# A change to a kernel

A Trainium2 kernel in raw Bass. Each change is traced through the code before it is run; then its result is given, and at the end why.

## The inputs

From the reference program:

~~~python
kernel_name = 'mk_early_fusion_d1_tok_img512_r4_da2184'
~~~

The reference program's inputs, by name, type and shape:

~~~text
x: float32 [16, 3, 224, 224]
txt: float32 [16, 128, 128]
L0_tok_W: float32 [128, 2352]
L0_tok_b: float32 [128]
L0_tok_class_token: float32 [1, 128]
L0_tok_pos_embed: float32 [65, 128]
L0_attn_Wqk: float32 [128, 256]
L0_attn_bqk: float32 [256]
L0_attn_lepe_w: float32 [128, 1, 3]
L0_attn_lepe_b: float32 [128]
L0_ffn_gate_w: float32 [8, 128]
L0_ffn_biases: float32 [8]
L0_ffn_w1: float32 [8, 128, 256]
L0_ffn_w3: float32 [8, 128, 256]
L0_ffn_w2: float32 [8, 256, 128]
L0_ffn_sw1: float32 [128, 256]
L0_ffn_sw3: float32 [128, 256]
L0_ffn_sw2: float32 [256, 128]
~~~

## The kernel

This version passes the check below. Parts that the changes do not touch are left out, as marked.

~~~python
import numpy as np
import concourse.bass as bass
from concourse import mybir
from contextlib import ExitStack
F32 = mybir.dt.float32
F32R = mybir.dt.float32r
BF16 = mybir.dt.bfloat16
I32 = mybir.dt.int32
U32 = mybir.dt.uint32
ALU = mybir.AluOpType
ACT = mybir.ActivationFunctionType
AX = mybir.AxisListType
P = 128
B, CH, IMG, GRID = 16, 3, 224, 8
PATCH = IMG // GRID
IN_D = CH * PATCH * PATCH
KB = IN_D // P
KR = IN_D - KB * P
D = 128
NP_, NT = GRID * GRID, 128
SEQ = 1 + NP_ + NT
NTOK = B * SEQ
H, HD = 8, 16
G = B // 2
LN_EPS, Z_EPS = 1e-5, 1e-6
E, HID = 8, 256
J = 3 * G + 1
CLS = J - 1
NID = J * P
CAP = 3328
TILES = (2 * NTOK - E) // P + E
# ... lines 32 to 45 left out
C_IOTA = C_ONES + E
C_HALF = C_IOTA + TILES
C_SPLIT = C_HALF + 6
C_VALID = C_SPLIT + 4
NCONST = C_VALID + 1
# ... lines 51 to 59 left out
    for half, at in enumerate((1 + np.arange(P) // 2, 1 + NP_ + np.arange(P))):
# ... lines 61 to 78 left out
def build(nc, patches, txt, w_tok, cls, pos, wqk, bqk, small, gate_b,
# ... lines 80 to 83 left out
    with ctx:
# ... lines 85 to 88 left out
        def sem(name):
            return ctx.enter_context(nc.semaphore(name))
        def sems(name, n):
            return [sem(f"{name}{i}") for i in range(n)]
        cst = sb("cst", [P, NCONST])
# ... lines 94 to 101 left out
        wqk_sb = sb("wqk_sb", [P, 2 * D])
# ... lines 103 to 106 left out
        bq = sb("bq", [4, 2 * D], BF16)
        gateb_sb = sb("gateb_sb", [P, E])
        tri_b = sb("tri_b", [P, P], BF16)
        ones_b = sb("ones_b", [P, P], BF16)
        base_b = sb("base_b", [1, 4, E], BF16)
        cosx = sb("cosx", [P, 3, 2 * D])
        sinx = sb("sinx", [P, 3, 2 * D])
        w13 = sb("w13", [P, E, 2 * HID])
        w2_sb = sb("w2_sb", [P, E, 2, D])
        sw13 = sb("sw13", [P, 2 * HID])
        sw2_sb = sb("sw2_sb", [P, 2, D])
# ... lines 118 to 120 left out
        hrow = sb("hrow", [P, J, D])
        st1, st2 = sb("st1", [P, J, 6]), sb("st2", [P, J, 6])
        mv1, mv2 = sb("mv1", [P, J, 2]), sb("mv2", [P, J, 2])
        lv1, lv2 = sb("lv1", [P, J]), sb("lv2", [P, J])
        rs1, rs2 = sb("rs1", [P, J]), sb("rs2", [P, J])
        nm1, nm2 = sb("nm1", [P, J]), sb("nm2", [P, J])
        xrow = [sb(f"xrow{i}", [P, 3, D]) for i in range(2)]
        xm = [sb(f"xm{i}", [P, 2, D]) for i in range(2)]
        xT = [sb(f"xT{i}", [P, 2 * SEQ]) for i in range(2)]
        att = sb("att", [P, 5, 3, 2 * D])
        ex, ft, cc, ss, rr = (att[:, i, :, :] for i in range(5))
        qq = sb("qq", [P, 2, SEQ, 2])
# ... lines 133 to 136 left out
        zl, zr = sb("zl", [P, 2 * SEQ]), sb("zr", [P, 2 * SEQ])
        ot = sb("ot", [P, 2 * SEQ])
        hl = [sb(f"hl{i}", [P, 2 * SEQ]) for i in range(2)]
# ... lines 140 to 145 left out
        kc = sb("kc", [P, 1])
        kv_c = sb("kv_c", [P, D])
        bank = [pb(f"bank{i}") for i in range(8)]
        GATE_AT, PLACE_AT, TOTAL_AT = 400, 440, 480
# ... lines 150 to 179 left out
        sh_s = [sb(f"sh_s{m}", [P, 3 * P]) for m in range(2)]
        sh_h = [sb(f"sh_h{m}", [P, 3 * P]) for m in range(2)]
# ... lines 182 to 192 left out
        YC = 6
        CHUNKS = [(a, min(a + YC, J)) for a in range(0, J, YC)]
# ... lines 195 to 201 stand in the diff
        cls_dve, cls_act, cls_pe = sem("cls_dve"), sem("cls_act"), sem("cls_pe")
        C_STAT, C_NM, C_FT, C_KVC = 1, 2, 3, 4
        C_LV, C_RS, C_ROW, C_COL, C_EX, C_SET = 1, 2, 3, 6, 7, 10
        C_ROWT, C_QK, C_QKT, C_KV = 1, 2, 3, 4
# ... lines 206 to 215 stand in the diff
        den_done, num_done, zl_done, zr_done, ot_done = (
            sem(n) for n in ("den_done", "num_done", "zl_done", "zr_done", "ot_done"))
        lc_done, tap_done, hl_done, s_done = sem("lc_done"), sem("tap_done"), sem("hl_done"), sem("s_done")
        sr_done, h2_done = sem("sr_done"), sem("h2_done")
        bs2, st2_done, lv2_done, rs2_done, nm2_done, x2_done = (
            sem(n) for n in ("bs2", "st2_done", "lv2_done", "rs2_done", "nm2_done", "x2_done"))
# ... lines 222 to 226 left out
        sh_up, sh_act, sh_mul, sh_down, sh_add = (
            sem(n) for n in ("sh_up", "sh_act", "sh_mul", "sh_down", "sh_add"))
# ... lines 229 to 237 left out
        def after(eng, s, value):
            if not isinstance(value, int) or value > 0:
                eng.wait_ge(s, value)
        def tiles_of(g):
            return list(range(3 * g, 3 * g + 3)) + ([CLS] if g == G - 1 else [])
        def rows_of(j):
# ... lines 244 to 253 stand in the diff
        def slot(u, back):
            return (u - back) % SLOTS
# ... lines 256 to 273 left out
        def out_views(c):
# ... lines 275 to 281 left out
            return views + [(o[1:1 + NP_, :, g, :], hrow[:, 3 * g, :]) for g in range(g0, g1)]
        @block.sync
        def _(sp):
# ... lines 285 to 305 stand in the diff
            for e in range(E):
                row = sp.value_load(tab_p[0:1, e:e + 1], min_val=0, max_val=E * CAP - P)
                sp.dma_start(xs_dram[bass.ds(row, P), :], pad[:]).then_inc(padded, 16)
            sp.wait_ge(scattered, 16 * 2 * J)
            sp.wait_ge(padded, 16 * (E + 1))
# ... lines 311 to 326 left out
            for c, (a, b) in enumerate(CHUNKS):
                rows = rows_of(a)
# ... lines 329 to 338 left out
        def _(act):
            A = nc.scalar.activation
            act.dma_start(cls_in[:, 0, :], cls[:, :].broadcast_to([B, D])).then_inc(s_cls, 16)
            act.dma_start(cls_in[:, 1, :], pos[0:1, :].broadcast_to([B, D])).then_inc(s_cls, 16)
            act.dma_start(cst[:], consts[:, :]).then_inc(s_cst, 16)
            act.dma_start(wqk_sb[:], wqk[:, :]).then_inc(s_wqk, 16)
            act.dma_start(bq_in[:], bqk[:, :].broadcast_to([4, 2 * D])).then_inc(s_bq, 16)
            act.dma_start(posb[:], pos[1:1 + P, :]).then_inc(s_pos, 16)
            act.dma_start(hrow[:, 1:3, :], txt[0:2].rearrange("b t d -> t b d")).then_inc(txt_loaded[0], 16)
            act.dma_start(cols[:], small[:, :]).then_inc(s_cols, 16)
# ... lines 349 to 359 stand in the diff
                nc.scalar.copy(x2T[:, 3 * P * g:3 * P * g + 3 * P], bank[6][:, 0:3 * P]).then_inc(x2T_done, 1)
            def columns1(g):
                act.wait_ge(xt_turned, g + 1)
                after(act, hl_done, g - 1)
                nc.scalar.copy(xT[g % 2][:, 2:2 * SEQ], bank[2][:, 0:2 * (SEQ - 1)]).then_inc(xT_done, 1)
            def scores(g):
# ... lines 366 to 375 stand in the diff
                act.wait_ge(xT_done, g + 1)
                after(act, s_done, g - 1)
                A(hl[g % 2][:], xT[g % 2][:], ACT.Identity, bias=cols[:, 3:4], scale=cols[:, 1:2]).then_inc(lc_done, 1)
            def queries(g):
                act.wait_ge(qT_done, g + 1)
                after(act, num_done, g)
# ... lines 382 to 411 stand in the diff
            def norm2(g):
                act.wait_ge(nm2_done, g + 1)
                for j in range(3 * g, 3 * g + 3):
                    last = A(xd[:, j, :, 0:D], hrow[:, j, :].rearrange("p (o d) -> p o d", o=1).broadcast_to([P, 2, D]),
                             ACT.Identity, bias=nm2[:, j:j + 1], scale=rs2[:, j:j + 1])
                last.then_inc(x2_done, 1)
# ... lines 418 to 422 left out
            A(xcls[:], hrow[0:B, CLS, :], ACT.Identity, bias=nm1[0:B, CLS:J], scale=rs1[0:B, CLS:J]).then_inc(cls_act, 1)
            act.wait_ge(cls_pe, C_ROWT)
            nc.scalar.copy(xclsT[:], bank[6][:, 0:B]).then_inc(cls_act, 1)
            for i in range(2):
# ... lines 427 to 471 stand in the diff
                last = A(lv2[0:rows, at], mv2[0:rows, at, 1], ACT.Ln, bias=LN_EPS)
            last.then_inc(lv2_done, 1)
            act.wait_ge(lv2_done, G)
            for rows, at in last_tiles:
# ... lines 476 to 507 stand in the diff
                at, q = slot(u, 0), u % 2
                act.wait_ge(up_done[at], turns(n, u, 0))
                after(act, hm_done[slot(u, 2)], turns(n, u, 2))
                A(hs[q][:], bank[2 + q][:, 0:HID], ACT.Silu).then_inc(silu_done[at], 1)
# ... lines 512 to 537 left out
            for c, (a, b) in enumerate(CHUNKS):
                rows = rows_of(a)
# ... lines 540 to 548 left out
        def _(pool):
# ... lines 550 to 566 left out
            for g in range(G):
# ... lines 568 to 571 left out
                for j in tiles_of(g):
                    rows = rows_of(j)
# ... lines 574 to 592 left out
        def _(dve):
# ... lines 594 to 599 left out
            def tile_stats(st, mv, tiles, s, seen):
                for j in tiles:
                    V.bn_stats(st[0:rows_of(j), j, :], hrow[0:rows_of(j), j, :]).then_inc(s, 1)
                seen[0] += len(tiles)
                dve.wait_ge(s, seen[0])
                for j in tiles:
                    last = V.bn_aggr(mv[0:rows_of(j), j, :], st[0:rows_of(j), j, :])
                return last
            seen1, seen2 = [0], [0]
            def less_mean(nm, mv, rs, rows, at):
# ... lines 610 to 617 stand in the diff
            def patch_stats(g):
                dve.wait_ge(hp_done, g + 1)
# ... lines 620 to 664 stand in the diff
            def attended(g):
                dve.wait_ge(zr_done, g + 1)
                dve.wait_ge(num_done, g + 1)
                V.tensor_tensor(ot[:], bank[4][:, 0:2 * SEQ], zr[:], ALU.mult).then_inc(ot_done, 1)
# ... lines 669 to 680 left out
            def choices(g):
# ... lines 682 to 700 left out
                first = 0 if g > 0 else 1
# ... lines 702 to 733 left out
            V.scalar_tensor_tensor(out=bq[:], in0=bq_h[:, 2, :], scalar=split[:, 2:3], in1=bq_sel[:, 1, :],
                                   op0=ALU.mult, op1=ALU.add).then_inc(bq_done, 1)
            V.tensor_copy(tri_b[:], cst[:, C_TRI:C_TRI + P]).then_inc(small_set, 1)
            V.tensor_copy(base_b[:], cst[0:1, C_BASE:C_BASE + E].rearrange("p (o e) -> p o e", o=1)
                          .broadcast_to([1, 4, E])).then_inc(small_set, 1)
            text_stats(0)
# ... lines 740 to 751 stand in the diff
            dve.wait_ge(cls_dve, C_KVC)
# ... lines 753 to 790 stand in the diff
                    V.tensor_tensor(hrow[:, 3 * c:3 * c + 3, :], bank[3][:, 0:3 * D].rearrange("p (t d) -> p t d", t=3),
                                    hrow[:, 3 * c:3 * c + 3, :], ALU.add).then_inc(sh_add, 1)
                else:
                    V.tensor_tensor(hrow[0:B, CLS, :], bank[3][0:B, 0:D], hrow[0:B, CLS, :], ALU.add).then_inc(sh_add, 1)
            def remainder_w13(e):
# ... lines 796 to 804 stand in the diff
            dve.wait_ge(h2_done, G + 1)
            tile_stats(st2, mv2, [CLS], bs2, seen2).then_inc(st2_done, 1)
            positions(G - 2)
            dve.wait_ge(rs2_done, G)
            dve.wait_ge(st2_done, G + 1)
# ... lines 810 to 813 left out
            for j in tiles_of(G - 1):
                rows = rows_of(j)
# ... lines 816 to 831 stand in the diff
            def every_tile(ap):
                return ap.rearrange("p (o e) -> p o e", o=1).broadcast_to([P, TILES, E])
            iota = cst[:, C_IOTA:C_IOTA + TILES]
# ... lines 835 to 838 left out
            then(V.tensor_tensor_scan(te[:], cst[:, C_ONES:C_ONES + E], tf[:], 0.0, ALU.mult, ALU.add))
# ... lines 840 to 846 stand in the diff
            then(V.tensor_scalar(t_r[:, 0, :], t_e[:], float(CAP), None, ALU.mult))
            then(V.scalar_tensor_tensor(out=t_r[:, 1, :], in0=t_s[:], scalar=float(P), in1=t_r[:, 0, :],
                                        op0=ALU.mult, op1=ALU.add))
# ... lines 850 to 853 left out
            then(V.tensor_tensor(tn[:], n_e[:], cst[:, C_BASE:C_BASE + E], ALU.add))
            V.tensor_copy(tab_p[:], tn[:]).then_inc(tab_done, 1)
            shared_add(4)
# ... lines 857 to 875 stand in the diff
            dve.reg_mov(sent_reg, 0)
# ... lines 877 to 914 left out
            for c, (a, b) in enumerate(CHUNKS):
                rows = rows_of(a)
# ... lines 917 to 924 left out
                V.tensor_tensor(hrow[0:rows, a:b, :], hrow[0:rows, a:b, :], y_rows[0:rows, 1, a:b, :], ALU.add
                                ).then_inc(fin_done, 1)
# ... lines 927 to 934 stand in the diff
                for k in range(first, min(end, KB)):
                    if g == 0 and k in FIRST_AT:
                        pe.wait_ge(first_loaded[FIRST_AT[k]], 32)
                    M(bank[7][:, 0:D], xp[p][:, k, :], wt[:, k, :], start=(k == 0), stop=False)
                if end > KB:
                    if g == 0:
                        pe.wait_ge(s_wtok, 32)
# ... lines 942 to 962 stand in the diff
                T(bank[3][:, 0:P], s_all[:, g, 2:2 + P], ident)
# ... lines 964 to 969 left out
            def feature_rows(ps, src):
                T(ps[:, 0:P], src[:, 0, 0:D], ident)
# ... lines 972 to 991 stand in the diff
                             start=False, stop=(b == 1))
                last.then_inc(kv_done, 1)
            def attend(g):
# ... lines 995 to 1000 stand in the diff
                pe.wait_ge(qrc_done, g + 1)
                for b in range(2):
                    last = M(of_batch(bank[4][:, 0:2 * SEQ], b), kvm[:, b, :], qq[:, 1, :, b], start=True, stop=True)
                last.then_inc(num_done, 1)
            def turn_second(g):
                pe.wait_ge(x2_done, g + 1)
                after(pe, pr_done, g)
                for t, j in enumerate(tiles_of(g)):
                    rows = rows_of(j)
                    last = T(bank[6][:, P * t:P * t + rows], xd[0:rows, j, 0, 0:D], ident[0:rows, 0:rows])
                last.then_inc(x2_turned, 1)
            def gate(g):
                pe.wait_ge(x2T_done, g + 1)
                for t, j in enumerate(tiles_of(g)):
                    rows = rows_of(j)
                    last = M(bank[6][0:rows, GATE_AT + E * t:GATE_AT + E * t + E], x2T[:, P * j:P * j + rows], gate_sb,
                             start=True, stop=True)
                last.then_inc(gate_done, 1)
            def place(g):
                n = len(tiles_of(g))
                pe.wait_ge(both_done, g + 1)
                ps = bank[6][:, PLACE_AT:PLACE_AT + n * E]
# ... lines 1023 to 1029 left out
                if g == G - 1:
                    last = M(bank[6][:, TOTAL_AT:TOTAL_AT + E], ones_b[:], total[:], start=True, stop=True)
                last.then_inc(place_done, 1)
# ... lines 1033 to 1046 stand in the diff
            last.then_inc(cls_pe, 1)
# ... lines 1048 to 1079 stand in the diff
            def shared_down(c):
                n = shared_cols(c)[1]
                after(pe, sh_add, c)
                if c == 0:
                    pe.wait_ge(h2_done, G + 1)
                pe.wait_ge(sh_mul, 2 * c + 2)
                for t in range(max(n // P, 1)):
                    rows = min(n, P)
                    for m in range(2):
# ... lines 1089 to 1110 stand in the diff
            shared_down(SH - 1)
            pe.wait_ge(sh_add, SH)
# ... lines 1113 to 1132 left out
            def up(n, u):
                at, q = slot(u, 2), u % 2
                first = expert_at(u, 2)
# ... lines 1136 to 1147 left out
            def down(n, u):
                at, q = slot(u, 4), u % 2
                w = w2_sb[:].rearrange("p e k d -> p (e k d)")
                first = expert_at(u, 4)
# ... lines 1152 to 1205 left out
~~~

## The check

Each version is built for the chip and then run in the instruction-level simulator with its race detector on. The run must end, and the outputs must be finite and agree with the reference within bounds. A version can fail by a data race, a semaphore race, a deadlock, NaN or inf, wrong values, a read of memory that it has not written, or a refusal by the build. The simulator fills memory that was never written with NaN and refuses most reads of bytes that still belong to an earlier tile. The race detector takes semaphore waits and drains, with what follows from them, as order. Queue order serves between TensorE's matmuls and transposes, except in the row-tile case below; on another engine it does not order a compute instruction's write after an earlier compute instruction's read, whatever the distance. It also counts as data races, when nothing orders them, two engines on one PSUM bank and 32-partition quadrant, reads included; two matmuls from different row tiles of one tiling mode into one bank and quadrant; and two Pool instructions in which different Q7 cores both read or both write the same 16 partitions, the cores being counted from each operand's start partition. A wait on an engine's compute instruction covers its earlier compute instructions. Most reads of SBUF or PSUM bytes last written under another tensor's name are refused, padding included.

## Change 1, to the kernel above

~~~diff
--- before.py
+++ after.py
@@ -195,7 +195,7 @@
         first_loaded = sems("first_loaded", len(FIRST))
         s_cst, s_wtok, s_cls, s_pos, s_wqk, s_bq, s_cols, s_ids, s_wexp = (
             sem(n) for n in ("s_cst", "s_wtok", "s_cls", "s_pos", "s_wqk", "s_bq", "s_cols", "s_ids", "s_wexp"))
-        x_loaded, txt_loaded = sems("x_loaded", 2), sems("txt_loaded", G)
+        x_loaded, txt_loaded = sems("x_loaded", 2), sems("txt_loaded", 3)
         ones_set, turns_set, pad_set, ids_ready = sem("ones_set"), sem("turns_set"), sem("pad_set"), sem("ids_ready")
         chain = sem("chain")
         small_set, bq_done = sem("small_set"), sem("bq_done")
@@ -206,10 +206,12 @@
         tok_done, hp_done = sem("tok_done"), sem("hp_done")
         bs1, st1_done, lv1_done, rs1_done, nm1_done, xrow_done = (
             sem(n) for n in ("bs1", "st1_done", "lv1_done", "rs1_done", "nm1_done", "xrow_done"))
+        stx_done, lvx_done, rsx_done, nmx_done, xtext_done = (
+            sem(n) for n in ("stx_done", "lvx_done", "rsx_done", "nmx_done", "xtext_done"))
         xm_done, xt_turned, xT_done = sem("xm_done"), sem("xt_turned"), sem("xT_done")
         qka_done, qkb_done, exa_done, exb_done, fta_done, ftb_done = (
             sem(n) for n in ("qka_done", "qkb_done", "exa_done", "exb_done", "fta_done", "ftb_done"))
-        cs_done, rr_done = sem("cs_done"), sem("rr_done")
+        cs_done, rr_done, ks_done = sem("cs_done"), sem("rr_done"), sem("ks_done")
         qT_done, qrT_done, qc_done, qrc_done = sem("qT_done"), sem("qrT_done"), sem("qc_done"), sem("qrc_done")
         kv_done, kst_done, kvt_done, kvm_done, ksm_done = (
             sem(n) for n in ("kv_done", "kst_done", "kvt_done", "kvm_done", "ksm_done"))
@@ -244,10 +246,12 @@
             return B if j == CLS else P
         def text_cols(ap, at, b):
             return ap[:, at:at + 2 * NT].rearrange("p (t b) -> p t b", b=2)[:, :, b]
+        def texts_of(ap, first, end):
+            return ap[:, 3 * first:3 * end].rearrange("p (g t) -> p g t", t=3)[:, :, 1:3]
         def of_batch(ap, b):
             return ap.rearrange("p (t b) -> p t b", b=2)[:, :, b]
         def up_banks(c, m):
-            return [(0, 1), (4, 5), (2, 7)][(2 * c + m) % 3]
+            return [(0, 1), (2, 7), (4, 5)][(2 * c + m) % 3]
         SH = G + 1
         def shared_cols(c):
             return (384 * c, 384) if c < G else (CLS * P, B)
@@ -285,21 +289,30 @@
             w_of_block = w_tok[0:KB * P, :].rearrange("(q k) h -> q k h", k=KB)
             def patches_of(g):
                 return patches[g * IN_D:g * IN_D + KB * P, :].rearrange("(q k) t -> q k t", k=KB)
-            def load_text(g):
-                sp.dma_start(hrow[:, 3 * g + 1:3 * g + 3, :], txt[2 * g:2 * g + 2].rearrange("b t d -> t b d")
-                             ).then_inc(txt_loaded[g], 16)
             for i, (a, b) in enumerate(FIRST):
                 sp.dma_start(wt[:, a:b, :], w_of_block[:, a:b, :]).then_inc(first_loaded[i], 16)
                 sp.dma_start(xp[0][:, a:b, :], patches_of(0)[:, a:b, :]).then_inc(first_loaded[i], 16)
             sp.dma_start(wt_rest[:], w_tok[KB * P:IN_D + 1, :]).then_inc(s_wtok, 16)
             sp.wait_ge(ones_set, 2)
             sp.dma_start(xr[0][0:KR, :], patches[KB * P:IN_D, :]).then_inc(s_wtok, 16)
+            sp.dma_start(hrow[:, 4:6, :], txt[2:4].rearrange("b t d -> t b d")).then_inc(txt_loaded[1], 16)
             for g in range(1, G):
                 p = g % 2
                 after(sp, tok_done, g - 1)
                 sp.dma_start(xp[p], patches_of(g)).then_inc(x_loaded[p], 16)
                 sp.dma_start(xr[p][0:KR, :], patches[g * IN_D + KB * P:(g + 1) * IN_D, :]).then_inc(x_loaded[p], 16)
-                load_text(g)
+                if g == 1:
+                    texts = txt[4:B].rearrange("(g b) t d -> t g b d", b=2)
+                    rows = hrow[:, 6:CLS, :].rearrange("p (g t) d -> p g t d", t=3)
+                    for b in range(2):
+                        sp.dma_start(rows[:, :, 1 + b, :], texts[:, :, b, :]).then_inc(txt_loaded[2], 16)
+                if g == 2:
+                    sp.dma_start(sw13[:, 0:HID], sw1[:, :]).then_inc(s_wexp, 16)
+                    sp.dma_start(sw13[:, HID:2 * HID], sw3[:, :]).then_inc(s_wexp, 16)
+                    sp.dma_start(sw2_sb[:], sw2.rearrange("(k q) d -> q k d", q=P)).then_inc(s_wexp, 16)
+                    sp.dma_start(w13[:, :, 0:HID], w1.rearrange("e d h -> d e h")).then_inc(s_wexp, 16)
+                    sp.dma_start(w13[:, :, HID:2 * HID], w3.rearrange("e d h -> d e h")).then_inc(s_wexp, 16)
+                    sp.dma_start(w2_sb[:], w2.rearrange("e (k q) d -> q e k d", q=P)).then_inc(s_wexp, 16)
             sp.wait_ge(pad_set, 2)
             sp.dma_start(xs_dram[E * CAP:, :], pad[:]).then_inc(padded, 16)
             sp.wait_ge(tab_done, 1)
@@ -349,11 +362,12 @@
             act.dma_start(gateb_sb[:], gate_b[:, :].broadcast_to([P, E])).then_inc(s_cols, 16)
             act.dma_start(dest_sb[:], dests[:, :]).then_inc(s_ids, 16)
             act.preload_act_table_set("natural_log_exp_and_others")
+            def inverse_log(g):
+                act.wait_ge(den_done, g + 1)
+                A(zl[:], bank[5][:, 0:2 * SEQ], ACT.Ln, bias=Z_EPS).then_inc(zl_done, 1)
             def inverse(g):
-                act.wait_ge(den_done, g + 1)
+                act.wait_ge(zl_done, g + 1)
                 after(act, ot_done, g)
-                A(zl[:], bank[5][:, 0:2 * SEQ], ACT.Ln, bias=Z_EPS).then_inc(zl_done, 1)
-                act.wait_ge(zl_done, g + 1)
                 A(zr[:], zl[:], ACT.Exp, scale=-1.0).then_inc(zr_done, 1)
             def columns2(g):
                 act.wait_ge(x2_turned, g + 1)
@@ -366,10 +380,11 @@
                 act.wait_ge(gate_done, g + 1)
                 nc.scalar.copy(sc[:, 3 * g:3 * g + 3, :], bank[6][:, GATE_AT:GATE_AT + 3 * E].rearrange(
                     "p (j e) -> p j e", e=E)).then_inc(sc_done, 1)
-            def exps(g):
+            def exps_most(g):
                 act.wait_ge(qka_done, g + 1)
                 after(act, ftb_done, g)
                 A(ex[:, 0:2, :], bank[0][:].rearrange("p (t c) -> p t c", t=2), ACT.Exp, bias=-1.0).then_inc(exa_done, 1)
+            def exps_rest(g):
                 act.wait_ge(qkb_done, g + 1)
                 A(ex[:, 2, :], bank[1][:, 0:2 * D], ACT.Exp, bias=-1.0).then_inc(exb_done, 1)
             def centre_tap(g):
@@ -382,30 +397,45 @@
                 nc.scalar.copy(qq[:, 0, 1:SEQ, :].rearrange("p t b -> p (t b)"), bank[2][:, 0:2 * (SEQ - 1)]).then_inc(qc_done, 1)
             def turned_queries(g):
                 act.wait_ge(qrT_done, g + 1)
+                after(act, num_done, g)
                 nc.scalar.copy(qq[:, 1, 1:SEQ, :].rearrange("p t b -> p (t b)"), bank[3][:, 0:2 * (SEQ - 1)]).then_inc(qrc_done, 1)
-            def rstd(g, st_done, mv, lv, rs, lv_done, rs_done):
-                act.wait_ge(st_done, g + 1)
+            def rstd1(g):
+                act.wait_ge(st1_done, g + 1)
+                at = slice(3 * g, 3 * g + 1)
+                A(lv1[:, at], mv1[:, at, 1], ACT.Ln, bias=LN_EPS).then_inc(lv1_done, 1)
+                act.wait_ge(lv1_done, g + 1)
+                A(rs1[:, at], lv1[:, at], ACT.Exp, scale=-0.5).then_inc(rs1_done, 1)
+            def rstd_texts(turn, first, end):
+                act.wait_ge(stx_done, end)
+                A(texts_of(lv1, first, end), texts_of(mv1[:, :, 1], first, end), ACT.Ln, bias=LN_EPS).then_inc(lvx_done, 1)
+                act.wait_ge(lvx_done, turn)
+                A(texts_of(rs1, first, end), texts_of(lv1, first, end), ACT.Exp, scale=-0.5).then_inc(rsx_done, 1)
+            def rstd2(g):
+                act.wait_ge(st2_done, g + 1)
                 at = slice(3 * g, 3 * g + 3)
-                A(lv[:, at], mv[:, at, 1], ACT.Ln, bias=LN_EPS).then_inc(lv_done, 1)
-                act.wait_ge(lv_done, g + 1)
-                A(rs[:, at], lv[:, at], ACT.Exp, scale=-0.5).then_inc(rs_done, 1)
-            def rstd1(g):
-                rstd(g, st1_done, mv1, lv1, rs1, lv1_done, rs1_done)
-            def rstd2(g):
-                rstd(g, st2_done, mv2, lv2, rs2, lv2_done, rs2_done)
+                A(lv2[:, at], mv2[:, at, 1], ACT.Ln, bias=LN_EPS).then_inc(lv2_done, 1)
+                act.wait_ge(lv2_done, g + 1)
+                A(rs2[:, at], lv2[:, at], ACT.Exp, scale=-0.5).then_inc(rs2_done, 1)
             def key_sums(g):
                 act.wait_ge(kst_done, g + 1)
                 for b in range(2):
                     last = A(ksm[:, b, :], mask, ACT.Copy, scale=kst[:, b:b + 1])
                 last.then_inc(ksm_done, 1)
-            def norm1(g):
+            def row1(g, t):
+                j = 3 * g + t
+                return A(xrow[g % 2][:, t, :], hrow[:, j, :], ACT.Identity, bias=nm1[:, j:j + 1], scale=rs1[:, j:j + 1])
+            def norm_texts(g):
+                act.wait_ge(nmx_done, min(g, 2) + 1)
+                after(act, kv_done, g - 1)
+                row1(g, 1)
+                row1(g, 2).then_inc(xtext_done, 1)
+            def norm_patches(g):
                 act.wait_ge(nm1_done, g + 1)
                 after(act, kv_done, g - 1)
-                for t in range(3):
-                    j = 3 * g + t
-                    last = A(xrow[g % 2][:, t, :], hrow[:, j, :], ACT.Identity, bias=nm1[:, j:j + 1], scale=rs1[:, j:j + 1])
-                last.then_inc(xrow_done, 1)
+                row1(g, 0).then_inc(xrow_done, 1)
+            def by_turns(g):
                 act.wait_ge(xrow_done, g + 1)
+                after(act, kv_done, g - 1)
                 for b in range(2):
                     last = A(xm[g % 2][:, b, :], xrow[g % 2][:, 0, :], ACT.Copy, scale=cst[:, C_HALF + b:C_HALF + b + 1])
                 last.then_inc(xm_done, 1)
@@ -427,45 +457,57 @@
                 nc.scalar.copy(xT[i][:, 0:2], bank[6][:, 0:2]).then_inc(cls_act, 1)
             act.wait_ge(cls_pe, C_QK)
             A(ex_c[:], bank[1][0:B, 0:2 * D], ACT.Exp, bias=-1.0).then_inc(cls_act, 1)
-            act.wait_ge(cls_pe, C_QKT)
-            for i in range(2):
-                nc.scalar.copy(qq[:, i, 0, :], bank[6][:, 32:34]).then_inc(cls_act, 1)
-            nc.scalar.copy(kc[:], bank[6][:, 64:65]).then_inc(cls_act, 1)
             act.wait_ge(s_cols, 32)
-            rstd1(0)
-            norm1(0)
-            act.dma_start(sw13[:, 0:HID], sw1[:, :]).then_inc(s_wexp, 16)
-            act.dma_start(sw13[:, HID:2 * HID], sw3[:, :]).then_inc(s_wexp, 16)
-            act.dma_start(sw2_sb[:], sw2.rearrange("(k q) d -> q k d", q=P)).then_inc(s_wexp, 16)
-            act.dma_start(w13[:, :, 0:HID], w1.rearrange("e d h -> d e h")).then_inc(s_wexp, 16)
-            act.dma_start(w13[:, :, HID:2 * HID], w3.rearrange("e d h -> d e h")).then_inc(s_wexp, 16)
-            act.dma_start(w2_sb[:], w2.rearrange("e (k q) d -> q e k d", q=P)).then_inc(s_wexp, 16)
-            for i in range(G):
+            for i in range(-1, G):
+                if i == 0:
+                    act.wait_ge(cls_pe, C_QKT)
+                    for k in range(2):
+                        nc.scalar.copy(qq[:, k, 0, :], bank[6][:, 32:34]).then_inc(cls_act, 1)
+                    nc.scalar.copy(kc[:], bank[6][:, 64:65]).then_inc(cls_act, 1)
                 if i >= 1:
                     inverse(i - 1)
-                if i >= 2:
-                    columns2(i - 2)
-                columns1(i)
-                if i >= 2:
-                    scores(i - 2)
-                exps(i)
-                centre_tap(i)
-                queries(i)
+                if i >= 0:
+                    exps_most(i)
+                    by_turns(i)
+                    exps_rest(i)
+                    centre_tap(i)
                 if i >= 1:
                     rstd2(i - 1)
-                turned_queries(i)
+                if i + 1 < G:
+                    if i < 2:
+                        rstd_texts(i + 2, i + 1, G if i == 1 else i + 2)
+                    norm_texts(i + 1)
+                if i >= 1:
+                    norm2(i - 1)
+                if i >= 0:
+                    queries(i)
+                if i >= 1:
+                    columns2(i - 1)
                 if i + 1 < G:
                     rstd1(i + 1)
-                key_sums(i)
+                    norm_patches(i + 1)
+                if i >= 0:
+                    key_sums(i)
                 if i >= 1:
-                    norm2(i - 1)
+                    scores(i - 1)
+                if i >= 0:
+                    turned_queries(i)
                 if i + 1 < G:
-                    norm1(i + 1)
+                    columns1(i + 1)
+                if i >= 0:
+                    inverse_log(i)
+            def shared_silu(c, m):
+                n = shared_cols(c)[1]
+                act.wait_ge(sh_up, 2 * c + m + 1)
+                after(act, sh_mul, 2 * c - 1 + m)
+                A(sh_s[m][:, 0:n], bank[up_banks(c, m)[0]][:, 0:n], ACT.Silu).then_inc(sh_act, 1)
             inverse(G - 1)
+            act.preload_act_table(ACT.Silu)
             act.wait_ge(s_done, G)
             nc.scalar.copy(s_col[:].rearrange("p (g b) -> p g b", b=2), s_all[:, :, 0:2]).then_inc(s_done, 1)
-            columns2(G - 2)
-            scores(G - 2)
+            shared_silu(0, 0)
+            shared_silu(0, 1)
+            act.preload_act_table_set("natural_log_exp_and_others")
             act.wait_ge(st2_done, G + 1)
             last_tiles = [(P, slice(3 * (G - 1), CLS)), (B, slice(CLS, J))]
             for rows, at in last_tiles:
@@ -476,32 +518,26 @@
                 last = A(rs2[0:rows, at], lv2[0:rows, at], ACT.Exp, scale=-0.5)
             last.then_inc(rs2_done, 1)
             act.preload_act_table(ACT.Silu)
-            def shared_silu(c):
-                n = shared_cols(c)[1]
-                for m in range(2):
-                    act.wait_ge(sh_up, 2 * c + m + 1)
-                    after(act, sh_mul, 2 * c - 1 + m)
-                    A(sh_s[m][:, 0:n], bank[up_banks(c, m)[0]][:, 0:n], ACT.Silu).then_inc(sh_act, 1)
             def round_w13(e):
                 part = slice(e * 2 * HID, (e + 1) * 2 * HID)
                 nc.scalar.copy(w13_h[:, part], w13_flat[:, part]).then_inc(wh_done, 1)
             act.wait_ge(s_wexp, 96)
-            shared_silu(0)
+            shared_silu(1, 0)
             act.wait_ge(x2_turned, G)
             nc.scalar.copy(x2T[:, 3 * P * (G - 1):3 * P * (G - 1) + 3 * P + B], bank[6][:, 0:3 * P + B]).then_inc(x2T_done, 1)
             for j in tiles_of(G - 1):
                 rows = rows_of(j)
                 nc.scalar.copy(xd[0:rows, j, 1, 0:D], xd[0:rows, j, 0, 0:D]).then_inc(twice_done, 1)
-            shared_silu(1)
+            shared_silu(1, 1)
             act.wait_ge(gate_done, G)
             nc.scalar.copy(sc[:, 3 * (G - 1):CLS, :], bank[6][:, GATE_AT:GATE_AT + 3 * E].rearrange("p (j e) -> p j e", e=E))
             nc.scalar.copy(sc[0:B, CLS, :], bank[6][0:B, GATE_AT + 3 * E:GATE_AT + 4 * E]).then_inc(sc_done, 1)
-            shared_silu(2)
-            round_w13(0)
-            for c in range(3, SH):
-                shared_silu(c)
-                for e in range(c - 2, E if c == SH - 1 else c - 1):
-                    round_w13(e)
+            for c in range(2, SH):
+                shared_silu(c, 0)
+                shared_silu(c, 1)
+                if c >= 3:
+                    for e in range(2 * (c - 3), min(2 * (c - 2), E)):
+                        round_w13(e)
             sent_reg = act.alloc_register("sent")
             act.reg_mov(sent_reg, 0)
             def gate(n, u):
@@ -610,8 +646,12 @@
                 return V.scalar_tensor_tensor(out=nm[0:rows, at], in0=mv[0:rows, at, 0], scalar=-1.0, in1=rs[0:rows, at],
                                               op0=ALU.mult, op1=ALU.mult)
             def text_stats(g):
-                dve.wait_ge(txt_loaded[g], 16)
-                tile_stats(st1, mv1, [3 * g + 1, 3 * g + 2], bs1, seen1)
+                dve.wait_ge(txt_loaded[min(g, 2)], 32 if g >= 2 else 16)
+                tile_stats(st1, mv1, [3 * g + 1, 3 * g + 2], bs1, seen1).then_inc(stx_done, 1)
+            def mean_texts(turn, first, end):
+                dve.wait_ge(rsx_done, turn)
+                V.scalar_tensor_tensor(out=texts_of(nm1, first, end), in0=texts_of(mv1[:, :, 0], first, end), scalar=-1.0,
+                                       in1=texts_of(rs1, first, end), op0=ALU.mult, op1=ALU.mult).then_inc(nmx_done, 1)
             def patch_rows(g):
                 dve.wait_ge(tok_done, g + 1)
                 V.tensor_tensor(hrow[:, 3 * g, :], bank[7][:, 0:D], posb[:], ALU.mult).then_inc(hp_done, 1)
@@ -620,45 +660,49 @@
                 tile_stats(st1, mv1, [3 * g], bs1, seen1).then_inc(st1_done, 1)
             def mean1(g):
                 dve.wait_ge(rs1_done, g + 1)
-                less_mean(nm1, mv1, rs1, P, slice(3 * g, 3 * g + 3)).then_inc(nm1_done, 1)
+                less_mean(nm1, mv1, rs1, P, slice(3 * g, 3 * g + 1)).then_inc(nm1_done, 1)
             def mean2(g):
                 dve.wait_ge(rs2_done, g + 1)
                 less_mean(nm2, mv2, rs2, P, slice(3 * g, 3 * g + 3)).then_inc(nm2_done, 1)
-            def elu(g):
+            def elu_most(g):
                 dve.wait_ge(exa_done, g + 1)
-                after(dve, kv_done, g)
+                after(dve, ks_done, g)
                 V.scalar_tensor_tensor(out=ft[:, 0:2, :], in0=ex[:, 0:2, :], scalar=1.0,
                                        in1=bank[0][:].rearrange("p (t c) -> p t c", t=2),
                                        op0=ALU.min, op1=ALU.max).then_inc(fta_done, 1)
+            def elu_rest(g):
                 dve.wait_ge(exb_done, g + 1)
                 V.scalar_tensor_tensor(out=ft[:, 2, :], in0=ex[:, 2, :], scalar=1.0, in1=bank[1][:, 0:2 * D],
                                        op0=ALU.min, op1=ALU.max).then_inc(ftb_done, 1)
             def turn_parts(g):
                 dve.wait_ge(fta_done, g + 1)
                 dve.wait_ge(ftb_done, g + 1)
-                V.tensor_tensor(cc[:], ft[:], cosx[:], ALU.mult)
                 f = ft[:].rearrange("p t (h a e) -> p (t h) a e", a=2, e=HD // 2)
                 V.tensor_tensor(ss[:].rearrange("p t (h a e) -> p (t h) a e", a=2, e=HD // 2), f[:, :, ::-1, :],
-                                sinx[:].rearrange("p t (h a e) -> p (t h) a e", a=2, e=HD // 2), ALU.mult
-                                ).then_inc(cs_done, 1)
+                                sinx[:].rearrange("p t (h a e) -> p (t h) a e", a=2, e=HD // 2), ALU.mult)
+                V.tensor_tensor(cc[:], ft[:], cosx[:], ALU.mult).then_inc(cs_done, 1)
             def turn(g):
                 dve.wait_ge(cs_done, g + 1)
+                after(dve, kv_done, g)
+                after(dve, qrT_done, g)
                 V.tensor_tensor(rr[:], cc[:], ss[:], ALU.add).then_inc(rr_done, 1)
             def heads(g):
                 dve.wait_ge(kv_done, g + 1)
                 after(dve, num_done, g)
+                after(dve, ksm_done, g)
                 V.tensor_tensor(kst[:], bank[4][:, 2 * D:2 * D + 2], kc[:].broadcast_to([P, 2]), ALU.add).then_inc(kst_done, 1)
                 V.tensor_tensor(kvt[:], bank[4][:, 0:2 * D].rearrange("p (b c) -> p b c", b=2),
                                 mask.rearrange("p (o c) -> p o c", o=1).broadcast_to([P, 2, D]), ALU.mult).then_inc(kvt_done, 1)
                 dve.wait_ge(kvt_done, g + 1)
                 V.tensor_tensor(kvm[:], kvt[:], kv_c[:].rearrange("p (o c) -> p o c", o=1).broadcast_to([P, 2, D]),
                                 ALU.add).then_inc(kvm_done, 1)
-            def taps(g):
-                x, y = xT[g % 2], hl[g % 2]
+            def tap_before(g):
+                x, y, n = xT[g % 2], hl[g % 2], 2 * (SEQ - 1)
                 dve.wait_ge(lc_done, g + 1)
-                n = 2 * (SEQ - 1)
                 V.scalar_tensor_tensor(out=y[:, 2:2 + n], in0=x[:, 0:n], scalar=cols[:, 0:1], in1=y[:, 2:2 + n],
                                        op0=ALU.mult, op1=ALU.add).then_inc(tap_done, 1)
+            def tap_behind(g):
+                x, y, n = xT[g % 2], hl[g % 2], 2 * (SEQ - 1)
                 dve.wait_ge(tap_done, g + 1)
                 V.scalar_tensor_tensor(out=y[:, 0:n], in0=x[:, 2:2 + n], scalar=cols[:, 2:3], in1=y[:, 0:n],
                                        op0=ALU.mult, op1=ALU.add).then_inc(hl_done, 1)
@@ -740,12 +784,14 @@
             dve.wait_ge(cls_act, C_EX)
             V.scalar_tensor_tensor(out=ft_c[:], in0=ex_c[:], scalar=1.0, in1=bank[1][0:B, 0:2 * D],
                                    op0=ALU.min, op1=ALU.max).then_inc(cls_dve, 1)
+            mean_texts(1, 0, 1)
             dve.wait_ge(s_pos, 16)
             patch_rows(0)
             patch_stats(0)
             dve.wait_ge(cls_pe, C_KV)
             V.tensor_tensor(kv_c[:], bank[5][:, 0:D], mask, ALU.mult).then_inc(cls_dve, 1)
             mean1(0)
+            text_stats(1)
             dve.wait_ge(turns_set, 6)
             dve.wait_ge(s_cols, 32)
             dve.wait_ge(cls_act, C_SET)
@@ -753,38 +799,47 @@
             dve.wait_ge(small_set, 4)
             for i in range(G):
                 if i >= 1:
+                    mean1(i)
+                    heads(i - 1)
+                    tap_behind(i - 1)
+                if i == 1:
+                    for g in range(4, G):
+                        text_stats(g)
+                if i >= 2:
+                    choices(i - 2)
+                if i >= 1:
                     attended(i - 1)
                     mixed(i - 1)
-                if i >= 2:
-                    choices(i - 2)
-                elu(i)
+                elu_most(i)
                 if i >= 1:
                     second_rows(i - 1)
-                turn_parts(i)
-                if i + 1 < G:
-                    text_stats(i + 1)
-                turn(i)
-                if i >= 1:
                     second_stats(i - 1)
-                if i + 1 < G:
-                    patch_rows(i + 1)
-                    patch_stats(i + 1)
+                elu_rest(i)
+                if i == 0:
+                    mean_texts(2, 1, 2)
                 if i >= 2:
                     positions(i - 2)
                 if i >= 1:
                     mean2(i - 1)
-                heads(i)
+                if i == 1:
+                    mean_texts(3, 2, G)
+                turn_parts(i)
                 if i + 1 < G:
-                    mean1(i + 1)
-                taps(i)
-            def shared_mul(c):
+                    patch_rows(i + 1)
+                turn(i)
+                if i + 1 < G:
+                    patch_stats(i + 1)
+                tap_before(i)
+                if i == 0:
+                    text_stats(2)
+                    text_stats(3)
+            def shared_mul(c, m):
                 n = shared_cols(c)[1]
-                for m in range(2):
-                    dve.wait_ge(sh_act, 2 * c + m + 1)
-                    if m == 0:
-                        after(dve, sh_down, c)
-                    V.tensor_tensor(sh_h[m][:, 0:n], sh_s[m][:, 0:n], bank[up_banks(c, m)[1]][:, 0:n], ALU.mult
-                                    ).then_inc(sh_mul, 1)
+                dve.wait_ge(sh_act, 2 * c + m + 1)
+                if m == 0:
+                    after(dve, sh_down, c)
+                V.tensor_tensor(sh_h[m][:, 0:n], sh_s[m][:, 0:n], bank[up_banks(c, m)[1]][:, 0:n], ALU.mult
+                                ).then_inc(sh_mul, 1)
             def shared_add(c):
                 dve.wait_ge(sh_down, c + 1)
                 if c < G:
@@ -796,9 +851,13 @@
                 dve.wait_ge(wh_done, e + 1)
                 part = slice(e * 2 * HID, (e + 1) * 2 * HID)
                 V.tensor_tensor(w13_l[:, part], w13_flat[:, part], w13_h[:, part], ALU.subtract).then_inc(wl_done, 1)
+            heads(G - 1)
+            tap_behind(G - 1)
+            choices(G - 2)
             attended(G - 1)
             mixed(G - 1)
-            choices(G - 2)
+            shared_mul(0, 0)
+            shared_mul(0, 1)
             second_rows(G - 1)
             V.tensor_tensor(hrow[0:B, CLS, :], bank[3][0:B, 3 * D:4 * D], hrow[0:B, CLS, :], ALU.add).then_inc(h2_done, 1)
             second_stats(G - 1)
@@ -816,16 +875,18 @@
                 last = V.tensor_scalar(xd[0:rows, j, 0, 0:D], hrow[0:rows, j, :], rs2[0:rows, j:j + 1], nm2[0:rows, j:j + 1],
                                        ALU.mult, ALU.add)
             last.then_inc(x2_done, 1)
-            shared_mul(0)
             shared_add(0)
-            shared_mul(1)
+            shared_mul(1, 0)
+            shared_mul(1, 1)
             choices(G - 1)
             shared_add(1)
-            shared_mul(2)
+            shared_mul(2, 0)
+            shared_mul(2, 1)
             positions(G - 1)
             V.tensor_copy(n_e[:], bank[6][:, TOTAL_AT:TOTAL_AT + E]).then_inc(total_ready, 1)
             shared_add(2)
-            shared_mul(3)
+            shared_mul(3, 0)
+            shared_mul(3, 1)
             dve.wait_ge(total_ready, 1)
             def per_tile(ap):
                 return ap.rearrange("p (j o) -> p j o", o=1).broadcast_to([P, ap.shape[1], E])
@@ -840,7 +901,8 @@
             then(V.tensor_tensor(ge[:], per_tile(iota), every_tile(te[:]), ALU.is_ge))
             then(V.tensor_reduce(t_e[:], ge[:], AX.X, ALU.add))
             shared_add(3)
-            shared_mul(4)
+            shared_mul(4, 0)
+            shared_mul(4, 1)
             then(V.tensor_tensor(gn[:], ge[:], every_tile(tf[:]), ALU.mult))
             then(V.tensor_reduce(t_s[:], gn[:], AX.X, ALU.add))
             then(V.tensor_tensor(t_s[:], iota, t_s[:], ALU.subtract))
@@ -857,19 +919,20 @@
             def best_score(scores, best):
                 then(V.tensor_reduce(best, scores, AX.X, ALU.max))
             for c in range(5, SH):
-                shared_mul(c)
-                if c == 5:
+                shared_mul(c, 0)
+                shared_mul(c, 1)
+                if c == 6:
                     best_score(sc[:], top[:, 0, :])
                     then(V.tensor_tensor(eq[:], sc[:], per_tile(top[:, 0, :]), ALU.is_equal))
                     then(V.tensor_tensor(wk[:], eq[:], cst[:, C_RANK:C_RANK + E].rearrange("p (o e) -> p o e", o=1)
                                          .broadcast_to([P, J, E]), ALU.mult))
-                if c == 6:
+                if c == 7:
                     then(V.tensor_reduce(rk[:], wk[:], AX.X, ALU.max))
                     then(V.tensor_tensor(pick_u[:], wk[:], per_tile(rk[:]), ALU.is_equal))
                     then(V.scalar_tensor_tensor(out=eq[:], in0=pick_u[:], scalar=-1e30, in1=sc[:],
                                                 op0=ALU.mult, op1=ALU.add))
                     V.tensor_reduce(top[:, 1, :], eq[:], AX.X, ALU.max).then_inc(top_done, 1)
-                for e in range(c - 5, E if c == SH - 1 else c - 4):
+                for e in range(3 * (c - 5), min(3 * (c - 4), E)):
                     remainder_w13(e)
                 shared_add(c)
             sent_reg = dve.alloc_register("sent")
@@ -927,8 +990,9 @@
         @block.tensor
         def _(pe):
             M, T = nc.tensor.matmul, nc.tensor.transpose
-            def tokens(g, first, end):
+            def tokens(g, part):
                 p = g % 2
+                first, end = ((0, 5), (5, 10), (10, 15), (15, KB + 1))[part]
                 if first == 0:
                     after(pe, hp_done, g)
                     after(pe, x_loaded[p], 32 * (g // 2 + p))
@@ -942,21 +1006,21 @@
                     M(bank[7][:, 0:D], xr[p][0:KR + 1, :], wt_rest[:], start=False, stop=True).then_inc(tok_done, 1)
             def turn_rows(g):
                 pe.wait_ge(xrow_done, g + 1)
+                pe.wait_ge(xtext_done, g + 1)
                 after(pe, qc_done, g)
                 feature_rows(bank[2], xrow[g % 2]).then_inc(xt_turned, 1)
-            def project(g):
+            def project_tile(ps, lhs):
+                M(ps, ones_b[0:4, :], bq[:], start=True, stop=False)
+                return M(ps, lhs, wqk_sb[:], start=False, stop=True)
+            def project_most(g):
                 x = xT[g % 2]
                 pe.wait_ge(xT_done, g + 1)
                 after(pe, fta_done, g)
-                for t, ps, lhs in ((0, bank[0][:, 0:2 * D], x[:, 2:2 + P]),
-                                   (1, bank[0][:, 2 * D:4 * D], text_cols(x, 2 + P, 0)),
-                                   (2, bank[1][:, 0:2 * D], text_cols(x, 2 + P, 1))):
-                    if t == 2:
-                        after(pe, ftb_done, g)
-                    M(ps, ones_b[0:4, :], bq[:], start=True, stop=False)
-                    last = M(ps, lhs, wqk_sb[:], start=False, stop=True)
-                    if t > 0:
-                        last.then_inc((qka_done, qkb_done)[t - 1], 1)
+                project_tile(bank[0][:, 0:2 * D], x[:, 2:2 + P])
+                project_tile(bank[0][:, 2 * D:4 * D], text_cols(x, 2 + P, 0)).then_inc(qka_done, 1)
+            def project_rest(g):
+                after(pe, ftb_done, g)
+                project_tile(bank[1][:, 0:2 * D], text_cols(xT[g % 2], 2 + P, 1)).then_inc(qkb_done, 1)
             def mixed_rows(g):
                 pe.wait_ge(s_done, g + 1)
                 pe.wait_ge(qrc_done, g + 1)
@@ -972,20 +1036,23 @@
                 for b in range(2):
                     last = T(text_cols(ps, P, b), src[:, 1 + b, 0:D], ident)
                 return last
-            def sums(g):
+            def turn_queries(g):
                 pe.wait_ge(fta_done, g + 1)
                 pe.wait_ge(ftb_done, g + 1)
                 pe.wait_ge(xT_done, g + 1)
                 feature_rows(bank[2], ft).then_inc(qT_done, 1)
                 after(pe, ot_done, g)
                 for t in range(3):
-                    M(bank[4][:, 2 * D:2 * D + 2], ft[:, t, D:2 * D], cst[:, C_HALF + 2 * t:C_HALF + 2 * t + 2],
-                      start=(t == 0), stop=(t == 2))
-                pe.wait_ge(rr_done, g + 1)
+                    last = M(bank[4][:, 2 * D:2 * D + 2], ft[:, t, D:2 * D], cst[:, C_HALF + 2 * t:C_HALF + 2 * t + 2],
+                             start=(t == 0), stop=(t == 2))
+                last.then_inc(ks_done, 1)
+            def turn_turned(g):
                 after(pe, h2_done, g)
                 feature_rows(bank[3], rr).then_inc(qrT_done, 1)
-                after(pe, zl_done, g)
+            def sums(g):
+                pe.wait_ge(rr_done, g + 1)
                 pe.wait_ge(xm_done, g + 1)
+                after(pe, ot_done, g)
                 M(bank[4][:, 0:2 * D], rr[:, 0, D:2 * D], xm[g % 2][:].rearrange("p b d -> p (b d)"), start=True, stop=False)
                 for b in range(2):
                     last = M(bank[4][:, D * b:D * b + D], rr[:, 1 + b, D:2 * D], xrow[g % 2][:, 1 + b, :],
@@ -995,6 +1062,7 @@
                 pe.wait_ge(qc_done, g + 1)
                 pe.wait_ge(kvm_done, g + 1)
                 pe.wait_ge(ksm_done, g + 1)
+                after(pe, zl_done, g)
                 for b in range(2):
                     last = M(of_batch(bank[5][:, 0:2 * SEQ], b), ksm[:, b, :], qq[:, 0, :, b], start=True, stop=True)
                 last.then_inc(den_done, 1)
@@ -1033,14 +1101,16 @@
             pe.wait_ge(s_cst, 16)
             pe.wait_ge(cls_act, C_ROW)
             T(bank[6][:, 0:B], xcls[:], ident[0:B, 0:B]).then_inc(cls_pe, 1)
-            tokens(0, 0, 9)
+            tokens(0, 0)
+            tokens(0, 1)
             pe.wait_ge(small_set, 2)
             pe.wait_ge(s_wqk, 16)
             pe.wait_ge(bq_done, 1)
             pe.wait_ge(cls_act, C_COL)
             M(bank[1][0:B, 0:2 * D], ones_b[0:4, 0:B], bq[:], start=True, stop=False)
             M(bank[1][0:B, 0:2 * D], xclsT[:], wqk_sb[:], start=False, stop=True).then_inc(cls_pe, 1)
-            tokens(0, 9, KB + 1)
+            tokens(0, 2)
+            tokens(0, 3)
             pe.wait_ge(cls_dve, C_FT)
             for i in range(2):
                 last = T(bank[6][:, 32 * (1 + i):32 * (1 + i) + B], ft_c[:, D * i:D * i + D], ident[0:B, 0:B])
@@ -1048,32 +1118,42 @@
             M(bank[5][:, 0:D], ft_c[0:1, D:2 * D], xcls[0:1, :], start=True, stop=True).then_inc(cls_pe, 1)
             pe.wait_ge(small_set, 4)
             for i in range(G):
-                turn_rows(i)
-                if i + 1 < G:
-                    tokens(i + 1, 0, 5)
+                if i >= 1:
+                    tokens(i, 3)
+                    turn_queries(i - 1)
+                if i >= 2:
+                    turn_second(i - 2)
+                if i >= 1:
+                    sums(i - 1)
+                    turn_turned(i - 1)
                 if i >= 2:
                     gate(i - 2)
-                project(i)
+                turn_rows(i)
+                if i >= 1:
+                    attend(i - 1)
+                project_most(i)
+                if i + 1 < G:
+                    tokens(i + 1, 0)
                 if i >= 1:
                     mixed_rows(i - 1)
+                project_rest(i)
                 if i + 1 < G:
-                    tokens(i + 1, 5, 12)
+                    tokens(i + 1, 1)
                 if i >= 2:
                     place(i - 2)
                 if i + 1 < G:
-                    tokens(i + 1, 12, KB + 1)
-                sums(i)
-                attend(i)
-                if i >= 1:
-                    turn_second(i - 1)
+                    tokens(i + 1, 2)
             def shared_up(c, m):
                 at, n = shared_cols(c)
                 first, second = up_banks(c, m)
                 after(pe, sh_mul, 2 * c + m - 2)
+                if c == 0 and m == 0:
+                    pe.wait_ge(ftb_done, G)
                 if c == 0 and m == 1:
+                    pe.wait_ge(hp_done, G)
+                    pe.wait_ge(qc_done, G)
+                if c == 1 and m == 0:
                     pe.wait_ge(ot_done, G)
-                if c == 1 and m == 0:
-                    pe.wait_ge(hp_done, G)
                 x = x2T[:, at:at + n]
                 M(bank[second][:, 0:n], sw13[:, HID + P * m:HID + P * m + P], x, start=True, stop=True)
                 M(bank[first][:, 0:n], sw13[:, P * m:P * m + P], x, start=True, stop=True).then_inc(sh_up, 1)
@@ -1089,22 +1169,30 @@
                         last = M(bank[3][0:rows, D * t:D * t + D], sh_h[m][:, P * t:P * t + rows], sw2_sb[:, m, :],
                                  start=(m == 0), stop=(m == 1))
                 last.then_inc(sh_down, 1)
-            gate(G - 2)
+            turn_queries(G - 1)
             pe.wait_ge(s_wexp, 96)
             shared_up(0, 0)
+            turn_second(G - 2)
+            sums(G - 1)
+            turn_turned(G - 1)
+            gate(G - 2)
+            attend(G - 1)
+            shared_up(0, 1)
+            shared_up(1, 0)
             mixed_rows(G - 1)
-            shared_up(0, 1)
             place(G - 2)
-            shared_up(1, 0)
-            turn_second(G - 1)
             shared_down(0)
             shared_up(1, 1)
+            shared_up(2, 0)
+            turn_second(G - 1)
+            shared_up(2, 1)
             gate(G - 1)
-            shared_up(2, 0)
             shared_down(1)
-            shared_up(2, 1)
+            shared_up(3, 0)
             place(G - 1)
-            for c in range(3, SH):
+            shared_down(2)
+            shared_up(3, 1)
+            for c in range(4, SH):
                 shared_up(c, 0)
                 shared_down(c - 1)
                 shared_up(c, 1)
~~~

### Trace

**Step 1, the diff in order.**
- `txt_loaded` goes from G semaphores to 3. New: `stx/lvx/rsx/nmx/xtext_done`, `ks_done`.
- `texts_of` is new. `up_banks` becomes (0,1),(2,7),(4,5).
- SP batches the text loads for g≥2 and takes over the six expert-weight DMAs.
- ACT: inverse, exps and norm1 are split; rstd covers patch and text tiles apart; the loop runs from −1; `shared_silu(c, m)`; rounding is rescheduled.
- DVE: elu and taps are split; `ss` now precedes `cc`; heads, mean1 and tap_behind move one trip later; `shared_mul(c, m)`; remainder and top-score work move.
- PE: `tokens` by part, project and sums split, a new loop order and tail, new waits in `shared_up`.

**Step 2, text loads.** B=16, so `txt[4:B]` gives g=6. CLS=24, so `hrow[:, 6:CLS, :]` holds 18 tiles, again g=6. Both sides are [128,6,128]. Two DMAs give 32, and `32 if g >= 2 else 16` waits for all of it, so no partial count is trusted. Groups 0 and 1 have their own semaphores. The patch tiles 6, 9, ... are not written by these DMAs.

**Step 3, text statistics.** DVE raises `stx_done` in group order: 0; 1 before the loop; 2 and 3 at the end of trip 0; 4 to 7 in trip 1. ACT trips −1, 0 and 1 call (1,0,1), (2,1,2) and (3,2,8), waiting for 1, 2 and 8. Does trip 1 lock? ACT does `rstd2(0)` before `rstd_texts(3,2,8)`. DVE runs its statistics before `elu_most(1)` and `mean_texts(3,2,G)` after `mean2(0)`, which needs only that `rstd2(0)`. ACT's `norm_texts(2)` then gets `nmx_done` 3. There is no cycle. `mean_texts` reads `mv1` behind `rsx_done`, which follows `stx_done`, so the same-engine read is ordered.

**Step 4, the start.** ACT trip −1 ends in `columns1(0)`, which needs PE `turn_rows(0)`; that follows the class-token work and needs `xrow_done` 1. `mean1(0)` on DVE stands before the `C_SET` wait, so it does not need ACT's copies of trip 0. The copies from bank 6 come after `columns1(0)`; the next PE write there, `turn_second(0)`, waits `x2_done`, a later ACT instruction. Closed.

**Step 5, a middle trip, i=3.** PE starts with `tokens(3,3)`, `turn_queries(2)`, `turn_second(1)`, `sums(2)`.
- `turn_second(1)` needs `x2_done` 2: ACT trip 2. It needs `pr_done` 1: `positions(0)`, DVE trip 2.
- `sums(2)` needs `rr_done` 3 (DVE trip 2) and `xm_done` 3 (ACT trip 2).
- `turn_turned(2)` needs `h2_done` 2: DVE trip 2.
- `gate(1)` needs `x2T_done` 2: `columns2(1)`, ACT trip 2 after `queries(2)`.
- `attend(2)` needs `ksm_done` 3, from `key_sums(2)` in ACT trip 2. That needs `heads(2)` in DVE trip 3, behind `mean1(3)`, whose `rs1_done` 4 comes from `rstd1(3)`, which stands before `key_sums(2)`.

ACT's `norm_patches(3)` needs only that same `mean1(3)`. ACT then ends trip 2 with `columns1(3)`, fed by `turn_rows(3)` placed ahead of `attend(2)`, and `inverse_log(2)`. The order is consistent.

**Step 6, SBUF reuse.**
- `ft`: `elu_most` waits `ks_done`, which covers PE's transposes and key sums. DVE's own reads end at `cs_done`, waited in `turn`; with `cc` last, the wait covers `ss` too.
- `ss` and `cc` rewritten after `turn(g-1)` read them: `heads(g-1)` waited `kv_done`, which follows `rr_done`.
- `rr`: `turn` waits both `kv_done` and `qrT_done`, its two PE readers.
- `zl`: `inverse_log(g)` overwrites what the Exp of `inverse(g-1)` read on ACT, where queue order does not count. Between them `norm2(g-1)` waits `nm2_done`, which follows `attended(g-1)` and its `zr_done`. Ordered.
- `ksm`: `inverse_log(g-1)` waited `den_done` before `key_sums(g)`. `kst`: `after(dve, ksm_done, g)`.
- `xrow` and `xm`: `kv_done` g−1 covers `sums(g-2)` and, through its `xm_done` wait, the ACT readers.
- `xT`: `xt_turned` covers PE's earlier projections and `hl_done` the taps.

**Step 7, PSUM.** Bank 2 alternates under `xT_done` and `qc_done`; bank 3 under `qrc_done` and `h2_done`. Bank 4: key sums start after `ot_done` g; their group is closed before `sums` opens another with `start=True`. Does clearing the bank's bits matter? The PSUM page of the Trainium skill says `first_mm` clears bits and not data, and nothing accumulates on the sums later. `attend` overwrites after `kvm_done`, later than both reads in `heads`. Bank 5 is guarded by `zl_done` in `attend`.

**Step 8, the shared expert.** With k=2c+m, banks repeat at k−3, and `after(pe, sh_mul, 2 * c + m - 2)` is exactly mul k−3 done. First uses: banks 0/1 wait `ftb_done` G; 2/7 wait `hp_done` and `qc_done` G; 4/5 wait `ot_done` G, which follows the zl read. `sh_s` is guarded by `2 * c - 1 + m`, `sh_h` by `sh_down`. `shared_up(0,0)` has its x2T because `gate(0)` waited earlier on PE.

**Step 9, the tail as a possible deadlock.** PE reaches `shared_up(0,1)` and `(1,0)` before `mixed_rows(7)`; ACT needs only `sh_up` 2 for its first two Silus; DVE multiplies these, then does `second_rows(7)`. `turn_second(7)` waits `pr_done` 7, and `place(6)` precedes it. `shared_up(2,1)` needs `sh_mul` 3: `shared_mul(1,0)`, after `shared_add(0)`; `shared_down(0)` is issued already and silu(1,0) precedes ACT's wait for `x2_turned`. `shared_down(1)` needs `sh_mul` 4, and silu(1,1) precedes ACT's wait for gate(7). `shared_up(3,0)` needs 4, `shared_down(2)` needs 6, `shared_up(3,1)` needs 5; all these come before `shared_mul(3,*)`.

**Step 10, the weight split.** SH=9. ACT rounds 0–1, 2–3, 4–5, 6–7 at c=3..6. DVE takes 0–2, 3–5, 6–7 at c=5,6,7, each behind `wh_done` e+1, met by rounds from c=4, 5 and 6. All eight are made, and the top-score parts at c=6 and 7 run inside range(5,9). The table sets are switched to Silu and back before the Ln of the last tiles. Moving the loads to SP leaves `s_wexp` at 96; ACT and PE both wait for it.

**Step 11, what is unseen.** The bodies of `mixed`, `choices`, `positions` and the Pool block are left out; their semaphore use is unchanged by the diff.

**Step 12, forecast.** No fault was found. The riskiest new access is the `zl` write in `inverse_log`, closed by `act.wait_ge(nm2_done, g + 1)`; next is the key sum in bank 4, closed by `after(pe, ot_done, g)`. The version should pass, with the long reordering as the remaining risk.

Verdict before the run: it passes the check (chance of passing: 80 in 100).

### Result

The version passed the check. It also gave the right result on a Trainium2 chip.

## Why change 1 passed

A near version deadlocked:

~~~text
DeadlockException: Deadlock detected!
simulate(): machine quiescent with 18 timeline(s) still parked — deadlock:
  Core 0: DVE waits for ACT, ACT waits for PE, PE waits for DVE.
  The program has branches, so an instruction said to be still to come may never run.
  Core 0: DVE is stuck at I-1512 (TensorScalarPtr, kernel.py:652): rsx_done (Sem138) is 0 and must be >= 1. ACT I-570 (Activation, kernel.py:412) would add 1, but comes 5 instructions after I-563, where ACT is stuck; 2 more instructions would add to it.
  Core 0: ACT is stuck at I-563 (TensorCopy, kernel.py:462):
~~~

From that version to this one:

~~~diff
--- before.py
+++ after.py
@@ -458,10 +458,11 @@
             act.wait_ge(cls_pe, C_QK)
             A(ex_c[:], bank[1][0:B, 0:2 * D], ACT.Exp, bias=-1.0).then_inc(cls_act, 1)
-            act.wait_ge(cls_pe, C_QKT)
-            for i in range(2):
-                nc.scalar.copy(qq[:, i, 0, :], bank[6][:, 32:34]).then_inc(cls_act, 1)
-            nc.scalar.copy(kc[:], bank[6][:, 64:65]).then_inc(cls_act, 1)
             act.wait_ge(s_cols, 32)
             for i in range(-1, G):
+                if i == 0:
+                    act.wait_ge(cls_pe, C_QKT)
+                    for k in range(2):
+                        nc.scalar.copy(qq[:, k, 0, :], bank[6][:, 32:34]).then_inc(cls_act, 1)
+                    nc.scalar.copy(kc[:], bank[6][:, 64:65]).then_inc(cls_act, 1)
                 if i >= 1:
                     inverse(i - 1)
@@ -781,8 +782,8 @@
                           .broadcast_to([1, 4, E])).then_inc(small_set, 1)
             text_stats(0)
-            mean_texts(1, 0, 1)
             dve.wait_ge(cls_act, C_EX)
             V.scalar_tensor_tensor(out=ft_c[:], in0=ex_c[:], scalar=1.0, in1=bank[1][0:B, 0:2 * D],
                                    op0=ALU.min, op1=ALU.max).then_inc(cls_dve, 1)
+            mean_texts(1, 0, 1)
             dve.wait_ge(s_pos, 16)
             patch_rows(0)
~~~

The new `rsx_done` wait at the start is the one that the near version misplaced. PE issues the class-token transposes only after `pe.wait_ge(cls_dve, C_FT)`, and DVE gives that count with the `ft_c` operation. ACT's copies from bank 6 into `qq` and `kc` wait `cls_pe` at C_QKT, which those transposes give.

The near version put `mean_texts(1, 0, 1)` ahead of the `ft_c` operation on DVE, and ACT's C_QKT wait and copies ahead of the loop whose trip −1 issues `rstd_texts(1, 0, 1)`. DVE then waited for `rsx_done` 1, ACT I-570 stood behind the stuck copy I-563, and PE had no `ft_c`. That is the printed cycle DVE, ACT, PE; that PE stood at the C_FT wait is likely, as its line is not printed.

Here both edges are cut. `ft_c` is issued before `mean_texts(1, 0, 1)`, so PE can go on. `if i == 0:` holds ACT's copies back until trip −1 has issued `rstd_texts`, and the DVE wait on C_SET comes only after `mean1(0)`. By the code either move alone breaks this cycle (not run). The rule is from the code and the message: an engine stuck at a wait does not reach the increments behind it.

The trace in hindsight. Step 4 comes nearest: it places ACT's copies after trip −1 and `mean1(0)` before the C_SET wait. It never sets `mean_texts(1, 0, 1)` against `ft_c`, the order that failed nearby, and step 12 ranks `zl` as the risk instead.

Step 5, "needs only that same `mean1(3)`", is false: `norm_patches(3)` also waits `kv_done` 2, which `sums(1)` meets. Step 9, "ACT needs only `sh_up` 2", is false: `act.wait_ge(s_done, G)`, count 8, stands before both Silus. Neither opens a cycle.

The pass settles for this run the left-out `mixed`, `choices`, `positions` and Pool bodies of step 11. Steps 5 and 9 lean on `pr_done`, whose increment is not printed.

To carry over. When a change adds a cross-engine wait to a start-up sequence, list for each in-order engine what stands behind the new wait, and check that the instruction giving the count is not itself behind something that needs it.
